# A change to a kernel

A Trainium2 kernel in raw Bass. Each change is traced through the code before it is run; then its result is given, and at the end why.

## The inputs

From the reference program:

~~~python
kernel_name = 'mk_perceiver_d2_seqx_r2_6d8007'
~~~

The reference program's inputs, by name, type and shape:

~~~text
x: float32 [32, 32, 512]
ctx_1024: float32 [32, 257, 512]
L0_xattn_Wq: float32 [512, 512]
L0_xattn_bq: float32 [512]
L0_xattn_Wk: float32 [512, 512]
L0_xattn_bk: float32 [512]
L0_xattn_Wv: float32 [512, 512]
L0_xattn_bv: float32 [512]
L0_attn_ln_gamma: float32 [512]
L0_attn_ln_beta: float32 [512]
L0_attn_w_qkv: float32 [3072, 512]
L0_attn_w_out: float32 [512, 1024]
L0_attn_b_out: float32 [512]
L0_ffn_gate_w: float32 [16, 512]
L0_ffn_gate_bias: float32 [16]
L0_ffn_w1: float32 [16, 256, 512]
L0_ffn_w2: float32 [16, 512, 256]
L0_ffn_w3: float32 [16, 256, 512]
L0_ffn_ws1: float32 [256, 512]
L0_ffn_ws2: float32 [512, 256]
L0_ffn_ws3: float32 [256, 512]
L1_xattn_W_Q: float32 [512, 512]
L1_xattn_b_Q: float32 [512]
L1_xattn_W_K: float32 [512, 512]
L1_xattn_b_K: float32 [512]
L1_xattn_W_V: float32 [512, 512]
L1_xattn_b_V: float32 [512]
L1_xattn_W_O: float32 [512, 512]
L1_xattn_b_O: float32 [512]
L1_attn_wq: float32 [512, 64]
L1_attn_wk: float32 [512, 64]
L1_attn_wv: float32 [512, 64]
L1_attn_fcq_w: float32 [64, 1024]
L1_attn_fcq_b: float32 [1024]
L1_attn_fck_w: float32 [64, 1024]
L1_attn_fck_b: float32 [1024]
L1_attn_fcv_w: float32 [64, 1024]
L1_attn_fcv_b: float32 [1024]
L1_attn_fco_w: float32 [1024, 512]
L1_attn_fco_b: float32 [512]
L1_ffn_w12: float32 [8, 2048, 512]
L1_ffn_w3: float32 [8, 512, 1024]
L1_ffn_gate_w: float32 [8, 512]
~~~

## The kernel

This version passes the check below. Parts that the changes do not touch are left out, as marked.

~~~python
from contextlib import ExitStack
import numpy as np
import concourse.bass as bass
from concourse import mybir
F32 = mybir.dt.float32
F32R = mybir.dt.float32r
U32 = mybir.dt.uint32
ALU = mybir.AluOpType
ACT = mybir.ActivationFunctionType
AX_X = mybir.AxisListType.X
P = 128
B, NQ, D = 32, 32, 512
S = 257
SE = 258
T = B * NQ
NT = T // P
SEQ = P // NQ
DC = D // P
HALF = 512
NHALF = T // HALF
DH = 64
HH = 8
E0, I0, K0 = 16, 256, 4
G0, GK0 = 4, 2
# ... lines 25 to 31 stand in the diff
LN_EPS = 1e-5
F_SIZE, R_SIZE = 74 * 256, 69 * 256
R_CROSS, R_FOLD, F_CROSS = 32 * 256, 37 * 256, 33 * 256
N_SIZE, L_NORM = 3328, 4
class Links:
    def __init__(self, engine, sem):
        self.engine, self.sem, self.done, self.turn, self.k, self.per = engine, sem, 0, 0, 0, 0
    def enter(self, turn, per):
        self.turn, self.per, self.k = turn * per, per, 0
    def leave(self, turns):
        assert self.k == self.per, (self.k, self.per)
        self.done, self.turn, self.k, self.per = self.done + turns * self.per, 0, 0, 0
    def link(self, instruction):
        instruction.then_inc(self.sem, 1)
        self.k += 1
        self.engine.wait_ge(self.sem, self.turn + (self.done + self.k))
        if not self.per:
            self.done, self.k = self.done + 1, 0
class Area:
    def __init__(self, tensor, size, at=0):
        self.tensor, self.size, self.at = tensor, size, at
    def take(self, *shape):
        n = int(np.prod(shape))
        at, self.at = self.at, self.at + n + n % 2
        assert self.at <= self.size, ("arena", self.at, self.size)
        ap = self.tensor[:, at:at + n]
        if len(shape) > 1:
            names = "abcd"[:len(shape)]
            ap = ap.rearrange(f"p ({' '.join(names)}) -> p {' '.join(names)}", **dict(zip(names, shape)))
        return ap
def routed_tiles(layer):
    return ((K0, K1)[layer] * T + (E0, E1)[layer] * (P - 1)) // P
def build(nc, d, out):
    with ExitStack() as ctx:
        def sb(name, shape, dt=F32):
            return ctx.enter_context(nc.sbuf_tensor(name, shape, dt))
        layer_sems = []
        def sem(name):
            layer_sems.append(nc.alloc_semaphore(name=name))
            return layer_sems[-1]
# ... lines 72 to 76 left out
                def _(eng):
                    numbers = sorted(s.num for s in layer_sems)
                    while numbers:
                        n = next((n for n, v in enumerate(numbers) if v != numbers[0] + n), len(numbers))
                        eng.sem_clear(range(numbers[0], numbers[0] + n))
                        numbers = numbers[n:]
# ... lines 83 to 96 left out
        banks = ctx.enter_context(nc.psum_tensor("banks", [P, 8, 512], F32))
        ones, earlier = sb("ones", [P, P], F32R), sb("earlier", [P, P], F32R)
        def mm3(psum, lh, ll, rh, rl, first=True, last=True):
# ... lines 100 to 105 left out
        def row_statistics(eng, sem_added, count, passed, n):
            eng.wait_ge(sem_added, count)
            eng.sem_inc(passed, 1)
            dve.bn_stats(stats[:, n, :], x[:, n, :])
        def layer_norm(tag, affine=None, ahead=None, keep=None):
            f = Area(na, N_SIZE)
            L = 4
            xn = keep or [f.take(D) for _ in range(L)]
# ... lines 114 to 117 left out
            s_xn, s_xa, s_turned, s_hi, s_lo, s_links = (
# ... lines 119 to 133 left out
                def _(eng):
                    if ahead:
                        programs, loads, splits = ahead
                        programs[0](eng, loads)
                @block.gpsimd
                def _(eng):
                    if ahead:
                        programs, loads, splits = ahead
                        programs[2](eng, splits)
# ... lines 143 to 209 left out
                def _(eng):
                    for n in range(NT):
                        wait_normed(eng, n)
                        if n >= L:
                            eng.wait_ge(s_lo, n - L + 1)
                        for c in range(DC):
                            ins = pe.transpose(banks[:, n % L, c * P:(c + 1) * P], xn[n % LX][:, c * P:(c + 1) * P], ident[:])
                        ins.then_inc(s_turned, 1)
        def split_programs(tag, weights, staging):
            s_ld = [sem(f"{tag}_weight{k}") for k in range(len(weights))]
            s_hi = [sem(f"{tag}_high{k}") for k in range(len(weights))]
            s_w = [sem(f"{tag}_split{k}") for k in range(len(weights))]
            slots = len(staging)
# ... lines 223 to 231 left out
            def low(eng, which=range(len(weights))):
                for k in which:
                    hi, lo, _ = weights[k]
# ... lines 235 to 240 left out
        def gain_loads(eng=None):
# ... lines 242 to 247 left out
        def cross_one_head():
# ... lines 249 to 253 left out
            staging = [f.take(DC, D) for _ in range(3)]
# ... lines 255 to 260 left out
            xn = [n_area.take(D) for _ in range(4)]
# ... lines 262 to 274 left out
            s_mom, s_root, s_xn, s_turned, s_hi, s_lo, s_mm, s_out = (
# ... lines 276 to 279 left out
            def load_rows(eng, n, u):
                eng.dma_start(cl[u][0:SEQ, :], d["ctxLast"][bass.ds(SEQ * n, SEQ), :]).then_inc(s_cl[u], 16)
                for j in range(SEQ):
                    eng.dma_start(cn[u][j], d["ctx"][SEQ * n + j, 0:2 * P, :]
                                  .rearrange("(k p) e -> p k e", p=P)).then_inc(s_ctx[u][j], 16)
            jobs = [(h, c) for h in range(NHALF) for c in range(DC)]
            L, MB = 4, 4
# ... lines 287 to 289 left out
            with nc.sbuf_tensor("ra_fold", [P, R_FOLD], F32R) as ra2:
# ... lines 291 to 293 left out
                with nc.Block() as block:
# ... lines 295 to 307 left out
                    def _(eng):
# ... lines 309 to 312 left out
                        pool.affine_select(out=ident[:], in_=ident[:], compare_op=ALU.not_equal, fill=1.0,
                                           base=0, pattern=[[-1, P]], channel_multiplier=1).then_inc(s_id, 1)
# ... lines 315 to 404 left out
                        def turn(n):
                            eng.wait_ge(s_xn, n + 1)
                            if n >= L:
                                eng.wait_ge(s_lo, n - L + 1)
                            for c in range(DC):
                                ins = pe.transpose(banks[:, n % L, c * P:(c + 1) * P], xn[n % L][:, c * P:(c + 1) * P], ident[:])
                            ins.then_inc(s_turned, 1)
# ... lines 412 to 426 left out
            with nc.sbuf_tensor("fa_cross", [P, F_CROSS], F32) as fa2:
# ... lines 428 to 432 left out
                    def _(eng):
                        load_turned(eng, 1, 1)
                        load_rows(eng, 1, 1)
# ... lines 436 to 479 left out
                    def _(eng):
                        gain_loads(eng)
                        with eng.Fori(0, NT // 2 - 1) as i:
                            for u in range(2):
                                n = 2 * i + u
                                eng.wait_ge(s_sc, SEQ * n + 3 * SEQ)
                                load_turned(eng, n + 2, u)
                                eng.wait_ge(s_pv, SEQ * n + 2 * SEQ)
                                load_rows(eng, n + 2, u)
                    @block.gpsimd
                    def _(eng):
                        pool.memset(own, 1.0).then_inc(s_own, 1)
                        eng.wait_ge(s_own, 1)
                        pool.affine_select(out=own, in_=own, compare_op=ALU.is_ge, fill=0.0, base=0,
                                           pattern=[[-NQ, SEQ]], channel_multiplier=1).then_inc(s_own, 1)
                        eng.wait_ge(s_own, 2)
                        pool.affine_select(out=own, in_=own, compare_op=ALU.is_gt, fill=0.0, base=NQ,
                                           pattern=[[NQ, SEQ]], channel_multiplier=-1).then_inc(s_own, 1)
# ... lines 498 to 647 left out
        def self_attention(tag, low_rank):
            scale = float(DH) ** -0.5
            HD = HH * DH
# ... lines 651 to 700 left out
                def _(eng):
                    first_half[1][0](eng)
                    constant_loads(eng)
                @block.gpsimd
                def _(eng):
                    first_half[1][2](eng, (0, 1))
                    constants(eng)
                @block.scalar
                def _(eng):
                    for j, (h, k) in enumerate(jobs):
                        eng.wait_ge(s_mm, j + 1)
                        own = slice(0, DH if k else P)
                        act.activation((rqk, rv)[k][0][own, h * HALF:(h + 1) * HALF], banks[own, j, :],
                                       ACT.Copy).then_inc(s_hi, 1)
                        if j == 0:
                            first_half[1][1](eng, (0, 1))
                @block.vector
                def _(eng):
                    for j, (h, k) in enumerate(jobs):
                        eng.wait_ge(s_hi, j + 1)
                        tok, own = slice(h * HALF, (h + 1) * HALF), slice(0, DH if k else P)
                        dve.tensor_tensor((rqk, rv)[k][1][own, tok], banks[own, j, :],
                                          (rqk, rv)[k][0][own, tok].bitcast(F32), ALU.subtract)
                    wide = ones[DH:P, 0:1].bitcast(F32).to_broadcast([P - DH, T])
                    dve.tensor_copy(rv[0][DH:P, :], wide)
                    dve.tensor_scalar(rv[1][DH:P, :], wide, -1.0, None, ALU.add)
                @block.tensor
                def _(eng):
                    eng.wait_ge(s_w[0], 1)
                    for j, (h, k) in enumerate(jobs):
                        tok = slice(h * HALF, (h + 1) * HALF)
                        for c in range(DC):
                            ins = mm3(banks[:, j, :], w64[0][:, c, k * P:(k + 1) * P], w64[1][:, c, k * P:(k + 1) * P],
                                      xh[:, c, tok], xl[:, c, tok], c == 0, c == DC - 1)
                        ins.then_inc(s_mm, 1)
# ... lines 736 to 771 left out
        def half_of_heads(tag, low_rank, hh, scale, HD, EC, bo, pb, mask, ss, bqc, bkc, rqk, rv, buffers, programs,
# ... lines 773 to 781 left out
            with nc.Block() as block:
                rest = ((2,) if low_rank else (1, 2, 3)) if hh == 0 else None
                @block.sync
                def _(eng):
                    if hh:
                        programs[1][0](eng)
                    elif not low_rank:
                        programs[0](eng, (3,))
                        constant_loads(eng)
                @block.gpsimd
                def _(eng):
                    if hh:
                        programs[1][2](eng)
                    else:
                        if not low_rank:
                            constants(eng)
                        programs[2](eng, rest)
                @block.scalar
                def _(eng):
                    if hh:
                        programs[1][1](eng)
                    else:
                        programs[1](eng, rest)
# ... lines 805 to 816 left out
                def _(eng):
                    for j, (k, e, h) in enumerate(jobs):
                        if j >= NB:
                            eng.wait_ge(s_out, j - NB + 1)
                        cols, tok = slice(e * P, (e + 1) * P), slice(h * HALF, (h + 1) * HALF)
                        eng.wait_ge(s_w[0 if low_rank else k], 1)
                        if low_rank:
                            rows = slice(DH * k, DH * k + DH)
# ... lines 825 to 854 left out
            with nc.Block() as block:
                if hh == 0:
                    @block.sync
                    def _(eng):
                        following[0][0](eng)
                else:
                    @block.sync
                    def _(eng):
                        layer = int(low_rank)
                        for rows in (sorted_rows[layer], y_scratch[layer]):
                            wide = rows.rearrange("(j p) d -> p j d", p=P)
                            eng.dma_start(wide, zeros[:, 0:rows.shape[1]].unsqueeze(1)
                                          .to_broadcast(wide.shape)).then_inc(s_zeroed[layer], 16)
# ... lines 868 to 888 left out
                def _(eng):
# ... lines 890 to 913 left out
                    def blocks(n, u):
                        eng.wait_ge(s_tr, n + 1)
                        for j in range(SEQ):
                            rows = slice(NQ * j, NQ * j + NQ)
# ... lines 918 to 931 left out
                def _(eng):
# ... lines 933 to 960 left out
                    def add(n, u):
# ... lines 962 to 964 left out
                        dve.tensor_tensor(x[:, n, :], banks[:, 4 * u, :], x[:, n, :], ALU.add).then_inc(s_xa, 1)
# ... lines 966 to 981 left out
                def _(eng):
                    eng.sem_inc(s_s, LEAD)
                    eng.sem_inc(s_v, LEAD)
                    eng.sem_inc(s_o, LEAD)
                    def scores(n, u):
                        eng.wait_ge(s_qk, n + 1)
                        eng.sem_inc(s_began, 1)
                        for c in range(EC):
                            for j in range(SEQ):
                                own = slice(NQ * j, NQ * j + NQ)
                                for k in range(2):
                                    rows = slice(DH * k, DH * k + DH)
# ... lines 994 to 1006 left out
                    def p_v(n, u):
                        eng.wait_ge(s_vg, n + 1)
                        eng.wait_ge(s_pb, n + 1)
                        for h in range(HH):
                            rows = slice(DH * (h % 2), DH * (h % 2) + DH)
# ... lines 1012 to 1033 left out
        class Plan:
            def __init__(self, layer):
# ... lines 1036 to 1055 left out
                self.count = f.take(self.routed)
                self.offset = f.take(self.offsets, self.routed)
                E = self.experts
                self.end, self.expert = f.take(E), f.take(E)
                self.tiles, self.before, self.tri, self.ids = f.take(E), f.take(E), f.take(E, E), f.take(E)
# ... lines 1061 to 1066 stand in the diff
                self.sorted = sorted_rows[layer]
            def place(self, n):
                e, q = divmod(n, self.units)
                return (e * self.offsets + q // self.group) % self.groups * self.group * UNIT + q % self.group * UNIT
            def raw(self, n):
                if n < self.preloaded:
                    return self.staging[n], self.s_ld[n], 16
                if n < self.slots:
                    return tails[self.place(n) // UNIT][:, 3 * D:UNIT], self.s_fill[n - self.preloaded], 16
                b, k = (n - self.slots) % self.staged, (n - self.slots) // self.staged
                return self.staging[b], self.s_ld[b], 16 * (k + 1 + (b < self.preloaded))
# ... lines 1078 to 1088 stand in the diff
            tri, tiles, before = plan.tri, plan.tiles, plan.before
            gm, gk = f.take(NT, G0), f.take(NT, G0)
            mx, sm, rank = f.take(NT), f.take(NT), f.take(NT, E)
            first_slot = f.take(NT, E)
# ... lines 1093 to 1098 stand in the diff
            def compare(links, v, n, dst):
                a4, b4 = gt[:, :, 0:n, 0:n], eq[:, :, 0:n, 0:n]
                if n == E:
                    a4, b4 = gt, eq
# ... lines 1103 to 1108 left out
                links.link(dve.tensor_tensor(a4, a4, b4, ALU.add))
                links.link(dve.reduce_sum(dst, a4, AX_X))
            def load_gate(eng, _):
                if layer == 0:
                    eng.dma_start(gbias, d["L0_ffn_gate_bias"].partition_broadcast(P)).then_inc(s_ld, 16)
# ... lines 1114 to 1121 stand in the diff
                    act.activation(gate_high, gate, ACT.Copy).then_inc(s_gate, 1)
            def gate_lows(eng, _):
                pool.memset(gate, 0.0).then_inc(s_clear, 1)
                pool.memset(tri, 1.0).then_inc(s_tri, 1)
                for i in range(plan.offsets):
                    for g in range(plan.groups):
                        e = next(e for e in range(plan.groups) if ((e + plan.first) * plan.offsets + i) % plan.groups == g)
                        pool.memset(plan.rank_offset[:, i, e::plan.groups], float(g * plan.group * UNIT))
                eng.wait_ge(s_tri, 1)
                pool.affine_select(out=tri, in_=tri, compare_op=ALU.is_gt, fill=0.0, base=0,
# ... lines 1132 to 1137 stand in the diff
                eng.wait_ge(s_gate, 1)
                pool.tensor_tensor(gate_low, gate, gate_high.bitcast(F32), ALU.subtract).then_inc(s_gate, 1)
            layer_norm(norm, ahead=((load_gate, gate_highs, gate_lows), (0,), (0,)), keep=plan.xn)
            with nc.Block() as block:
# ... lines 1142 to 1147 stand in the diff
                    act.activation(logits[0:E].rearrange("e (h t) -> e h t", h=NHALF), banks[0:E, 4:4 + NHALF, :],
                                   ACT.Copy).then_inc(s_act, 1)
                    if layer == 0:
# ... lines 1151 to 1157 left out
                def _(eng):
# ... lines 1159 to 1171 left out
                    else:
# ... lines 1173 to 1175 left out
                        dve.tensor_tensor(t1, sel, mx.unsqueeze(2).to_broadcast([P, NT, E]),
                                          ALU.subtract).then_inc(s_in, 1)
                    compare(links, sel, E, rank)
                    dve.tensor_scalar(kept, rank, float(K), None, ALU.is_lt).then_inc(s_kept, 1)
# ... lines 1180 to 1232 left out
        def experts(tag, plan, w, to=None):
            STAGED = plan.staged
            U, R, K, FIRST_TILES = plan.units, plan.slots, plan.choices, plan.shared
            M = U // 2
            E, J = plan.experts, plan.routed
            units = U * plan.ranks
            y_dram = y_scratch[plan.layer]
            tiles = [("shared", t) for t in range(plan.shared)] + [("routed", j) for j in range(plan.routed)]
            TILES = len(tiles)
# ... lines 1242 to 1249 left out
            some, rank, end, nonempty, rank_end = (t.take(E) for _ in range(5))
# ... lines 1251 to 1253 left out
            mine = f.take(2, K)
            gh, gl = ([r.take(DC, P) for _ in range(2)] for _ in range(2))
            s_rows, s_stored = ([sem(f"{tag}_{n}{u}") for u in range(2)] for n in ("rows", "stored"))
            (s_hi, s_split, s_h, s_sg, s_hf, s_ht, s_hh, s_hl, s_y, s_kept, s_added, s_began, s_turned, s_xh, s_xl, s_links) = (
# ... lines 1258 to 1277 stand in the diff
                return tiles[i][0]
            def units_at(n):
                first = 2 * (n - 2) if plan.shared else START + 2 * n
                return [k for k in range(first, first + 2) if START <= k < R]
            def routed_before(i):
                return sum(kind == "routed" for kind, _ in tiles[:i])
            def shared_before(i):
                return sum(kind == "shared" for kind, _ in tiles[:i])
            def y_rows(k, t):
                pool.indirect_dma_start(x[:, t, :], None, y_dram, bass.IndirectOffsetOnAxis(
                    ap=plan.slot.bitcast(U32)[:, k, t:t + 1], axis=0), compute_op=ALU.add).then_inc(s_got[t], 16)
            def wait_stored(eng):
                for u in range(2):
                    eng.wait_ge(s_stored[u], 16 * ((plan.routed + 1 - u) // 2))
            with nc.Block() as block:
# ... lines 1293 to 1299 stand in the diff
                        if n >= R + STAGED:
                            eng.wait_ge(s_split, n - STAGED + 1)
                        elif n >= R and n - R < plan.preloaded:
                            eng.wait_ge(s_split, n - R + 1)
                        plan.load_unit(eng, w, n, e if r < E else E)
                    if to is not None:
                        s_out = sem("x_stored")
                        for half in range(2):
                            own = slice(half * NT // 2, (half + 1) * NT // 2)
                            for t in range(NT)[own]:
                                eng.wait_ge(s_got[t], 16 * K)
                            eng.dma_start(to[:, own, :], x[:, own, :]).then_inc(s_out, 16)
                        eng.wait_ge(s_out, 32)
                @block.gpsimd
                def _(eng):
                    for t in range(NT):
# ... lines 1316 to 1328 stand in the diff
                            eng.wait_ge(s_y, U * FIRST_TILES + q + 1)
                        else:
                            if q == 0 or at is None:
                                at = eng.value_load(plan.end.bitcast(U32)[0:1, e - plan.first:e - plan.first + 1], min_val=0,
                                                    max_val=U * TILES)
                            eng.wait_ge(s_y, at + (q + 1))
                        eng.sem_inc(s_began, 1)
                        pool.tensor_copy(hi, raw).then_inc(s_pair, 1)
                        eng.wait_ge(s_pair, n - R + 1)
                        pool.tensor_tensor(lo, raw, hi.bitcast(F32), ALU.subtract).then_inc(s_split, 1)
                    last = [eng.value_load(plan.stored.bitcast(U32)[0:1, u:u + 1], min_val=16, max_val=16 * J) for u in range(2)]
                    for u in range(2):
                        eng.wait_ge(s_stored[u], last[u])
                        eng.sem_inc(s_began, 1)
                    if plan.shared:
                        eng.wait_ge(s_added, plan.shared)
# ... lines 1345 to 1349 left out
                @block.scalar
                def _(eng):
                    def weights_high(n):
# ... lines 1353 to 1368 stand in the diff
                            eng.wait_ge(s_y, U * i + 2 * U)
                            if j >= 2:
                                eng.wait_ge(s_stored[j % 2], 16 * (j // 2))
                            eng.wait_ge(s_weighed, j + 1)
                            act.activation(ys[j % 2], banks[:, YB + i % 2, :], ACT.Copy,
# ... lines 1374 to 1376 left out
                    def count(i):
# ... lines 1378 to 1381 left out
                    def ready(m, needed):
                        eng.wait_ge(s_split, needed + (2 * m + 2))
                        eng.sem_inc(s_ready, 1)
                    def first_rows():
                        eng.wait_ge(s_tables, 2)
                        eng.wait_ge(plan.s_scattered, 16 * K * NT)
# ... lines 1388 to 1398 stand in the diff
                        for m in range(M):
                            n = M * i + m
                            eng.wait_ge(s_h, n + 1)
                            if n:
                                eng.wait_ge(s_hf, n)
                            act.activation(sg, banks[:, HB + n % 2, :].rearrange("p (u k t) -> p u k t", u=2, k=2)[:, :, 0, :],
                                           ACT.Silu).then_inc(s_sg, 1)
# ... lines 1406 to 1412 stand in the diff
                            if m < M - 1:
                                ready(m + 1, needed)
                            elif i + 1 < TILES:
                                ready(0, ahead)
# ... lines 1417 to 1420 left out
                        needed = ahead
                    keep_y(TILES - 1)
                    wait_stored(eng)
                @block.vector
# ... lines 1425 to 1436 stand in the diff
                        links.link(dve.reduce_sum(rank, pairs, AX_X))
                        links.link(dve.tensor_tensor(pairs, rank.unsqueeze(1).to_broadcast(square),
                                                     plan.ids.unsqueeze(2).to_broadcast(square), ALU.is_equal))
                        links.link(dve.tensor_tensor(pairs, pairs, nonempty.unsqueeze(1).to_broadcast(square), ALU.mult))
# ... lines 1441 to 1444 left out
                        eng.sem_inc(s_tables, 1)
                    def tile_tables(eng):
# ... lines 1447 to 1478 left out
                        eng.sem_inc(s_tables, 1)
                    def weigh_rows(j):
                        eng.wait_ge(s_rows[j % 2], 16 * (j // 2 + 1))
                        if j >= 2:
                            eng.wait_ge(s_weighed, j - 1)
                        row = xt[j % 2]
                        dve.scalar_tensor_tensor(mine[:, j % 2], row[:, D + K:D + 2 * K], plan.number[:, j:j + 1], row[:, D:D + K],
                                                 ALU.is_equal, ALU.mult).then_inc(s_mine, 1)
                        eng.wait_ge(s_mine, j + 1)
                        dve.reduce_sum(plan.slot_weight[:, j:j + 1], mine[:, j % 2], AX_X).then_inc(s_weighed, 1)
                    def rows_low(j):
                        eng.wait_ge(s_xh, j + 1)
                        dve.tensor_tensor(gl[j % 2], chunks(banks[:, XB, :]), gh[j % 2].bitcast(F32),
                                          ALU.subtract).then_inc(s_xl, 1)
                    def add_shared(i):
                        kind, t = tiles[i]
                        if kind == "shared":
                            eng.wait_ge(s_y, U * i + 2 * U)
                            dve.tensor_tensor(x[:, t, :], banks[:, YB + i % 2, :], x[:, t, :], ALU.add).then_inc(s_added, 1)
                    if plan.shared:
                        for n in range(START):
# ... lines 1500 to 1514 stand in the diff
                                eng.wait_ge(s_ht, n)
                            up3 = banks[:, HB + n % 2, :].rearrange("p (u k t) -> p u k t", u=2, k=2)[:, :, 1, :]
                            dve.tensor_tensor(hf, up3, sg, ALU.mult).then_inc(s_hf, 1)
                            eng.wait_ge(s_ht, n + 1)
                            if n:
                                eng.wait_ge(s_y, U + 2 * n)
                            turned = banks[:, TB, 0:2 * P].rearrange("p (u t) -> p u t", u=2)
                            dve.tensor_copy(hh_, turned).then_inc(s_hh, 1)
                            eng.wait_ge(s_hh, n + 1)
                            dve.tensor_tensor(hl, turned, hh_.bitcast(F32), ALU.subtract).then_inc(s_hl, 1)
                            for k in rows_at(i, m):
                                rows_low(k)
                            if m == 0 and i:
                                add_shared(i - 1)
                            for k in units_at(n):
                                weights_low(k)
                            if plan.shared and n == 0:
                                tile_tables(eng)
                    if plan.layer == 0:
                        for t in range(NT):
                            eng.wait_ge(s_got[t], 16 * K)
                            dve.bn_stats(stats[:, t, :], x[:, t, :])
                @block.tensor
                def _(eng):
                    eng.sem_inc(s_y, U)
                    def turn(j):
                        eng.wait_ge(s_rows[j % 2], 16 * (j // 2 + 1))
                        if j:
                            eng.wait_ge(s_xl, j)
# ... lines 1544 to 1549 stand in the diff
                            kind, j = tiles[i]
                            if kind == "shared":
                                self.at = [h % plan.groups * plan.group * UNIT for h in range(plan.offsets)]
                            else:
                                self.at, self.tile = [], j
# ... lines 1555 to 1558 left out
                        def pair(self, m, low, at):
                            base, start = self.at[2 * m // plan.group], 2 * m % plan.group * UNIT
# ... lines 1561 to 1564 left out
                        def part(self, q, low, at, n):
                            base = self.at[q // plan.group]
# ... lines 1567 to 1570 left out
                    def up(i, m, wt, which):
                        kind, j = tiles[i]
                        n = M * i + m
                        if 0 in which:
# ... lines 1575 to 1578 left out
                            eng.wait_ge(s_ready, n + 1)
# ... lines 1580 to 1589 left out
                    def turn_h(n):
                        eng.wait_ge(s_hf, n + 1)
                        if n:
                            eng.wait_ge(s_hl, n)
                        for u in range(2):
                            ins = pe.transpose(banks[:, TB, u * P:(u + 1) * P], hf[:, u, :], ident[:])
                        ins.then_inc(s_ht, 1)
                    def down(i, m, wt):
                        eng.wait_ge(s_hl, M * i + m + 1)
                        if m == 0 and i >= 2:
                            if tiles[i - 2][0] == "routed":
# ... lines 1601 to 1608 left out
                    wts = [Weights(i) for i in range(TILES)]
                    def load_offsets(i, m):
                        if M == 1:
                            if i + 2 < TILES and kind_of(i) == kind_of(i + 2) == "routed":
                                wts[i + 2].load()
# ... lines 1614 to 1623 stand in the diff
                        for m in range(M):
                            n = M * i + m
                            rows = rows_at(i, m)
                            after = (i, m + 1) if m < M - 1 else (i + 1, 0)
                            if i + 1 < TILES and kind_of(i) != kind_of(i + 1):
                                turn_h(n)
                                down(i, m, wt)
                                if rows:
                                    eng.wait_ge(s_tables, 2)
                                    for k in rows:
                                        wts[i + 1 + k].load()
# ... lines 1635 to 1647 left out
        def cross_heads():
# ... lines 1649 to 1656 left out
            staging = [f.take(DC, D) for _ in range(3)]
# ... lines 1658 to 1671 left out
            with nc.Block() as block:
# ... lines 1673 to 1687 left out
                def _(eng):
# ... lines 1689 to 1693 left out
                    pool.affine_select(out=own, in_=own, compare_op=ALU.is_ge, fill=0.0, base=0,
                                       pattern=[[-XD, 4]], channel_multiplier=1).then_inc(s_own, 1)
                    eng.wait_ge(s_own, 2)
                    pool.affine_select(out=own, in_=own, compare_op=ALU.is_gt, fill=0.0, base=XD,
                                       pattern=[[XD, 4]], channel_multiplier=-1).then_inc(s_own, 1)
# ... lines 1699 to 1702 left out
                def _(eng):
                    high(eng, (1, 2, 3))
# ... lines 1705 to 1719 left out
                def _(eng):
                    eng.wait_ge(s_w[0], 1)
                    for j, job in enumerate(jobs):
# ... lines 1723 to 1731 left out
                        else:
                            e, h = job
                            cols, tok = slice(e * P, (e + 1) * P), slice(h * HALF, (h + 1) * HALF)
# ... lines 1735 to 1758 left out
            with nc.Block() as block:
                @block.sync
                def _(eng):
                    with eng.Fori(0, B // 2 - 1) as i:
                        for u in range(2):
                            n = 2 * i + u + 2
                            eng.wait_ge(s_cl, n + 1)
                            eng.dma_start(stg[u][:, :, 0:S], d["ctxT"][n]).then_inc(s_ld[u], 16)
# ... lines 1767 to 1897 left out
                def _(eng):
                    eng.sem_inc(s_vp, 2)
                    eng.sem_inc(s_y, 1)
                    eng.sem_inc(s_sc, LEAD)
                    eng.sem_inc(s_pv, LEAD)
                    def keys_values(m, u, before=None):
# ... lines 1904 to 1907 left out
                        for e in range(DC):
                            if e >= 2:
                                eng.wait_ge(s_k, DC * m + (e - 1))
                            cols = slice(e * P, (e + 1) * P)
# ... lines 1912 to 1917 left out
                        for k in range(2):
                            eng.wait_ge(s_k, DC * m + (k + 3))
                            for c in range(DC):
                                rows = slice(k * P, (k + 1) * P)
# ... lines 1922 to 1924 left out
                    def scores(m, u):
# ... lines 1926 to 1929 left out
                        eng.sem_inc(s_began, 1)
                        for c in range(DC):
                            out = slice(XD * c, XD * c + XD)
                            for i in range(DC):
                                rows = slice(XD * i, XD * i + XD)
# ... lines 1935 to 1937 left out
                    def turn(g, j, after):
# ... lines 1939 to 1953 left out
                    def p_v(g, j):
# ... lines 1955 to 1958 left out
                        for i in range(DC):
                            for k in range(2):
                                for c in range(DC):
                                    own, cols = slice(XD * c, XD * c + XD), slice(i * P + XD * c, i * P + XD * c + XD)
# ... lines 1963 to 1990 left out
        for part in ("AB", "C", "DE", "F"):
            if not set(part) & set(d.get("stages", "ABCDEF")):
                continue
            with ExitStack() as stack:
                def area(name, shape, dt=F32):
# ... lines 1996 to 2015 stand in the diff
                else:
                    xh, xl = (area(name, [P, DC, T], F32R) for name in ("xh", "xl"))
                    fa, na, zeros = area("fa", [P, F_SIZE]), area("na", [P, N_SIZE]), area("zeros", [P, D + 8])
                    if part == "AB":
                        with nc.sbuf_tensor("ra_cross", [P, R_CROSS], F32R) as ra1:
# ... lines 2021 to 2033 left out
                def _(eng):
                    eng.dma_start(stored, x[:]).then_inc(s_out, 16)
                    eng.wait_ge(s_out, 16)
def layouts(i):
    def t(w):
        return np.swapaxes(w, -1, -2)
    def units(up1, up2, down):
        def up(w):
            return w.reshape(-1, P, DC, P).transpose(0, 3, 2, 1)
# ... lines 2043 to 2089 left out
~~~

## The check

Each version is built for the chip and then run in the instruction-level simulator with its race detector on. The run must end, and the outputs must be finite and agree with the reference within bounds. A version can fail by a data race, a semaphore race, a deadlock, NaN or inf, wrong values, a read of memory that it has not written, or a refusal by the build. The simulator fills memory that was never written with NaN and refuses most reads of bytes that still belong to an earlier tile.

## Change 1, to the kernel above

~~~diff
--- before.py
+++ after.py
@@ -25,7 +25,7 @@
 E1, I1, K1 = 8, 1024, 2
 XH, XD = 16, 32
 UNIT = 6 * D
-REST_R, TEMPS, TEMPS_R = 10 * 256, 43 * 256, 5 * 256
+REST_R = 10 * 256
 LEAD = 2
 FAR = 1e30
 MASKED = -3.4028234663852886e38
@@ -1061,6 +1061,8 @@
                 self.numbers, self.rank_offset = f.take(self.routed), f.take(self.offsets, E + 3)
                 self.small = f.take(64)
                 self.preloaded = self.first * U
+                self.early, self.split_early = U, 0 if self.shared else 4
+                self.lane = f.take(P)
                 self.s_ld = [sem(f"e{layer}_loaded{b}") for b in range(S_)]
                 self.s_fill = [sem(f"e{layer}_filled{n}") for n in range(self.preloaded, self.slots)]
                 self.s_zeroed, self.s_scattered = s_zeroed[layer], gather_sem(f"e{layer}_scattered")
@@ -1078,11 +1080,15 @@
             def load_unit(self, eng, w, n, expert):
                 dst, s_landed, _ = self.raw(n)
                 eng.dma_start(dst, w[expert * self.units + n % self.units]).then_inc(s_landed, 16)
+        def ring(plan, n):
+            at = plan.place(n)
+            return weights[:, at:at + 3 * D], weights[:, at + 3 * D:at + UNIT]
         def routing(tag, plan, norm, w):
             layer, E, K, J = plan.layer, plan.experts, plan.choices, plan.routed
             f, r = Area(temps, TEMPS), Area(temps_r, TEMPS_R)
             gate_high, gate_low, kept = r.take(DC, P), r.take(DC, P), r.take(NT, E)
-            gate, gbias = f.take(DC, P), f.take(E)
+            gate = f.take(DC, P) if plan.shared else plan.staging[0][:, 0:DC * P].rearrange("p (c e) -> p c e", c=DC)
+            gbias = f.take(E)
             logits = f.take(T)
             lg, sc, sel, t1 = (f.take(NT, E) for _ in range(4))
             gt, eq = f.take(NT, E, E), f.take(NT, E, E)
@@ -1093,6 +1099,7 @@
             steps, need = f.take(NT), f.take(E, NT)
             choice_slot, choice_weight = f.take(K, NT, E), f.take(K, NT, E)
             slot = f.take(K, NT)
+            s_early = sem(f"{tag}_early_high")
             s_ld, s_tri, s_clear, s_gate, s_mm, s_act, s_in, s_kept, s_links = (
                 sem(f"{tag}_{n}") for n in ("gate", "earlier", "cleared", "gate_split", "products", "activated", "shifted",
                                             "kept", "links"))
@@ -1114,8 +1121,8 @@
                 eng.wait_ge(s_clear, 1)
                 eng.dma_start(gate[:, :, 0:E], d["L0_ffn_gateT" if layer == 0 else "L1_ffn_gateT"]
                               .rearrange("(c p) e -> p c e", p=P)).then_inc(s_ld, 16)
-                for n in range(plan.first * plan.units):
-                    plan.load_unit(eng, w, n, E)
+                for n in range(plan.early):
+                    plan.load_unit(eng, w, n, E if plan.shared else 0)
             def gate_highs(eng, which):
                 if which:
                     eng.wait_ge(s_ld, 32 if layer == 0 else 16)
@@ -1132,6 +1139,7 @@
                                    pattern=[[1, E], [-1, E]], channel_multiplier=0)
                 exact = dict(allow_small_or_imprecise_dtypes=True)
                 pool.iota(steps, [[P, NT]], base=0, channel_multiplier=0, **exact)
+                pool.iota(plan.lane, [[1, P]], base=0, channel_multiplier=0, **exact)
                 pool.iota(plan.ids, [[1, E]], base=0, channel_multiplier=0, **exact)
                 pool.iota(plan.number, [[P, J]], base=0, channel_multiplier=1, **exact)
                 pool.iota(plan.numbers, [[1, J]], base=0, channel_multiplier=0, **exact).then_inc(s_tri, 1)
@@ -1142,6 +1150,15 @@
                 @block.sync
                 def _(eng):
                     eng.wait_ge(plan.s_zeroed, 32)
+                @block.gpsimd
+                def _(eng):
+                    for n in range(plan.split_early):
+                        hi, lo = ring(plan, n)
+                        raw, s_landed, count = plan.raw(n)
+                        eng.wait_ge(s_landed, count)
+                        pool.tensor_copy(hi, raw).then_inc(s_early, 1)
+                        eng.wait_ge(s_early, n + 1)
+                        pool.tensor_tensor(lo, raw, hi.bitcast(F32), ALU.subtract)
                 @block.scalar
                 def _(eng):
                     eng.wait_ge(s_mm, 1)
@@ -1258,20 +1275,19 @@
                 sem(f"{tag}_{n}") for n in ("w_high", "w_split", "h_products", "silu", "h", "h_turned", "h_high", "h_low", "y",
                                             "y_kept", "y_added", "began", "turned", "x_high", "x_low", "pool_links"))
             START = U if plan.shared else 6
-            s_ready = sem(f"{tag}_weights_ready")
+            EARLY = plan.split_early
+            one_hot = plan.staging[0][:, 0:NT * P].rearrange("p (t s) -> p t s", t=NT)
+            s_ready, s_hot = sem(f"{tag}_weights_ready"), sem(f"{tag}_one_hot")
             s_pair, s_tables, s_table_links = (sem(f"{tag}_{n}") for n in ("pool_high", "tables", "table_links"))
             HB, YB, XB, TB = 0, 2, 4, 6
             s_got = [gather_sem(f"{tag}_y_rows{t}") for t in range(NT)]
             s_mine, s_weighed = sem(f"{tag}_slot_weights"), sem(f"{tag}_slots_weighed")
-            def ring(n):
-                at = plan.place(n)
-                return weights[:, at:at + 3 * D], weights[:, at + 3 * D:at + UNIT]
             def rows_at(i, m):
                 ahead = i + 2 if M == 1 else i + 1
                 first = M == 1 and i + 1 < TILES and kind_of(i) == "shared" and kind_of(i + 1) == "routed"
                 if first:
                     return [0, 1]
-                if m != (0 if M == 1 else 1) or ahead >= TILES or tiles[ahead][0] != "routed":
+                if m != (0 if M == 1 else 1 if i else M - 1) or ahead >= TILES or tiles[ahead][0] != "routed":
                     return []
                 return [tiles[ahead][1]] if M > 1 or kind_of(i) == "routed" else []
             def kind_of(i):
@@ -1293,7 +1309,9 @@
                 @block.sync
                 def _(eng):
                     eng.wait_ge(s_tables, 1)
-                    for n in range(plan.preloaded, units):
+                    for n in range(plan.early, units):
+                        if n == R and not plan.shared:
+                            eng.wait_ge(s_turned, 1)
                         r = n // U - plan.first
                         if n % U == 0 and r < E:
                             e = eng.value_load(plan.expert.bitcast(U32)[0:1, r:r + 1], min_val=0, max_val=E - 1)
@@ -1316,13 +1334,15 @@
                         for k in range(K):
                             pool.indirect_dma_start(plan.sorted, bass.IndirectOffsetOnAxis(
                                 ap=plan.slot.bitcast(U32)[:, k, t:t + 1], axis=0), plan.rows[:, t, :], None).then_inc(plan.s_scattered, 16)
+                    if EARLY:
+                        eng.sem_inc(s_split, EARLY)
                     eng.wait_ge(s_tables, 2)
                     eng.wait_ge(s_split, R)
                     eng.sem_inc(s_began, 1)
                     at = None
                     for n in range(R, units):
                         e, q = divmod(n - R, U)
-                        hi, lo = ring(n)
+                        hi, lo = ring(plan, n)
                         raw, s_landed, count = plan.raw(n)
                         eng.wait_ge(s_landed, count)
                         if plan.shared and e == 0:
@@ -1353,16 +1373,18 @@
                         if n < R:
                             raw, s_landed, count = plan.raw(n)
                             eng.wait_ge(s_landed, count)
-                            act.activation(ring(n)[0], raw, ACT.Copy).then_inc(s_hi, 1)
+                            act.activation(ring(plan, n)[0], raw, ACT.Copy).then_inc(s_hi, 1)
                     def load_rows(j):
                         eng.dma_start(xt[j % 2], plan.sorted[j * P:(j + 1) * P, :]).then_inc(s_rows[j % 2], 16)
                     def rows_high(j):
                         if j < plan.routed:
                             eng.wait_ge(s_turned, j + 1)
                             act.activation(gh[j % 2], chunks(banks[:, XB, :]), ACT.Copy).then_inc(s_xh, 1)
-                            if j + 2 < plan.routed:
-                                eng.wait_ge(s_weighed, j + 1)
-                                load_rows(j + 2)
+                            following = [j + 2] if plan.shared or j > 1 else [2, 3] if j else []
+                            for k in following:
+                                if k < plan.routed:
+                                    eng.wait_ge(s_weighed, k - 1)
+                                    load_rows(k)
                     def keep_y(i):
                         kind, j = tiles[i]
                         if kind == "routed":
@@ -1388,11 +1410,11 @@
                         load_rows(0)
                         load_rows(1)
                     act.activation(table[:, 0:1], epst[:], ACT.Silu)
-                    for n in range(START):
+                    for n in range(EARLY, START):
                         weights_high(n)
                     if not plan.shared:
-                        first_rows()
                         rows_high(0)
+                        eng.wait_ge(s_tables, 2)
                     needed = count(0)
                     ready(0, needed)
                     for i, (kind, j) in enumerate(tiles):
@@ -1406,7 +1428,7 @@
                             for k in units_at(n):
                                 weights_high(k)
                             rows = rows_at(i, m)
-                            if plan.shared and 0 in rows:
+                            if plan.shared and 0 in rows or not plan.shared and n == 1:
                                 first_rows()
                             if m == 0 and i + 1 < TILES:
                                 ahead = count(i + 1)
@@ -1425,12 +1447,14 @@
                 def _(eng):
                     def weights_low(n):
                         if n < R:
-                            eng.wait_ge(s_hi, n + 1)
-                            hi, lo = ring(n)
+                            eng.wait_ge(s_hi, n + 1 - EARLY)
+                            hi, lo = ring(plan, n)
                             dve.tensor_tensor(lo, plan.raw(n)[0], hi.bitcast(F32), ALU.subtract).then_inc(s_split, 1)
                     links = Links(eng, s_table_links)
                     def expert_tables(eng):
                         links.link(dve.tensor_scalar(nonempty, plan.tiles, 0.0, None, ALU.is_gt))
+                        if not plan.shared:
+                            links.link(dve.memset(nonempty[:, 0:1], 1.0))
                         square = [P, E, E]
                         links.link(dve.tensor_tensor(pairs, nonempty.unsqueeze(1).to_broadcast(square), plan.tri, ALU.mult))
                         dve.tensor_tensor(end, plan.before, plan.tiles, ALU.add)
@@ -1500,15 +1524,26 @@
                             weights_low(n)
                     expert_tables(eng)
                     if not plan.shared:
+                        for k in range(K):
+                            for t in range(NT):
+                                if k == 0:
+                                    ins = dve.tensor_scalar(one_hot[:, t, :], plan.lane, plan.own_slot[:, k, t:t + 1], None,
+                                                            ALU.is_equal)
+                                else:
+                                    ins = dve.scalar_tensor_tensor(one_hot[:, t, :], plan.lane, plan.own_slot[:, k, t:t + 1],
+                                                                   one_hot[:, t, :], ALU.is_equal, ALU.add)
+                            links.link(ins)
+                        eng.sem_inc(s_hot, 1)
                         tile_tables(eng)
-                        for n in range(START):
+                        rows_low(0)
+                        for n in range(EARLY, START):
                             weights_low(n)
-                        weigh_rows(0)
-                        rows_low(0)
                     for i, (kind, j) in enumerate(tiles):
                         for m in range(M):
                             n = M * i + m
                             for k in rows_at(i, m):
+                                if k == 1 and not plan.shared:
+                                    weigh_rows(0)
                                 weigh_rows(k)
                             eng.wait_ge(s_sg, n + 1)
                             if n:
@@ -1544,6 +1579,14 @@
                         for c in range(DC):
                             cols = slice(c * P, (c + 1) * P)
                             ins = pe.transpose(banks[:, XB, cols], xt[j % 2][:, cols], ident[:])
+                        ins.then_inc(s_turned, 1)
+                    def pick_first():
+                        eng.wait_ge(s_hot, 1)
+                        for c in range(DC):
+                            cols = slice(c * P, (c + 1) * P)
+                            for t in range(NT):
+                                ins = pe.matmul(banks[:, XB, cols], plan.xn[t][:, cols], one_hot[:, t, :], start=t == 0,
+                                                stop=t == NT - 1)
                         ins.then_inc(s_turned, 1)
                     class Weights:
                         def __init__(self, i):
@@ -1614,10 +1657,10 @@
                         elif m and i + 1 < TILES and m - 1 < plan.offsets:
                             wts[i + 1].load()
                     if not plan.shared:
+                        pick_first()
                         eng.wait_ge(s_tables, 2)
                         for _ in range(plan.offsets):
                             wts[0].load()
-                        turn(0)
                     up(0, 0, wts[0], range(DC))
                     for i, (kind, j) in enumerate(tiles):
                         wt = wts[i]
@@ -1996,20 +2039,25 @@
                     return stack.enter_context(nc.sbuf_tensor(f"{name}_{part}", shape, dt))
                 if part in ("C", "F"):
                     REST = (48, 35)[part == "F"] * 256
-                    tails = None
                     rest, rest_r = area("rest", [P, REST]), area("rest_r", [P, REST_R], F32R)
                     plan = Plan(0 if part == "C" else 1)
                     na = plan.small
                     w = d["L0_units" if part == "C" else "L1_units"]
+                    if part == "C":
+                        xh, xl = (area(name, [P, DC, T], F32R) for name in ("xh", "xl"))
+                    with nc.sbuf_tensor(f"weights_{part}", [P, plan.slots * UNIT], F32R) as weights:
+                        pass
+                    kept_early = 0 if part == "C" else plan.early
+                    tails = [area(f"tail{n}", [P, UNIT]) for n in range(kept_early)]
+                    TEMPS, TEMPS_R = ((43 * 256, 5 * 256), (2960, 1088))[part == "F"]
                     with ExitStack() as opening:
-                        xh, xl = ((stack if part == "C" else opening).enter_context(
-                            nc.sbuf_tensor(f"{name}_{part}", [P, DC, T], F32R)) for name in ("xh", "xl"))
+                        if part == "F":
+                            xh, xl = (opening.enter_context(nc.sbuf_tensor(f"{name}_{part}", [P, DC, T], F32R))
+                                      for name in ("xh", "xl"))
                         temps = opening.enter_context(nc.sbuf_tensor(f"temps_{part}", [P, TEMPS], F32))
                         temps_r = opening.enter_context(nc.sbuf_tensor(f"temps_r_{part}", [P, TEMPS_R], F32R))
                         routing("ra" if part == "C" else "rb", plan, "nc" if part == "C" else "nf", w)
-                    with nc.sbuf_tensor(f"weights_{part}", [P, plan.slots * UNIT], F32R) as weights:
-                        pass
-                    tails = [area(f"tail{n}", [P, UNIT]) for n in range(plan.slots)]
+                    tails += [area(f"tail{n}", [P, UNIT]) for n in range(kept_early, plan.slots)]
                     experts("ea" if part == "C" else "eb", plan, w, None if part == "C" else stored)
                     if part == "C":
                         free_semaphores()
~~~

### Trace

1. The hunks in order.
- `TEMPS`, `TEMPS_R` leave the constants.
- `Plan`: `early = U`, `split_early` (0 or 4), and `lane` of 128 words in the rest area.
- `ring(plan, n)` becomes a function outside `experts`. The layer 1 `gate` becomes a view of `plan.staging[0]`.
- New semaphore `s_early`. `load_gate` loads `plan.early` units.
- `gate_lows` adds an iota into `plan.lane`.
- The routing block gains a gpsimd program that splits units 0..3 when `split_early` is 4.
- `experts`: `EARLY`, `one_hot` on `staging[0]`, `s_hot`; `rows_at` uses `M - 1` for tile 0.
- Sync starts at `plan.early` and waits `s_turned` at `n == R`.
- Pool adds `eng.sem_inc(s_split, EARLY)` after its scatters.
- Scalar: `rows_high` loads `[2, 3]` after tile 1; `first_rows` moves to n == 1; the high loop starts at `EARLY`.
- Vector: offset `s_hi` wait, forced `nonempty[:, 0:1]`, one-hot construction, `rows_low(0)` ahead of the low loop, `weigh_rows(0)` moved.
- Tensor: `pick_first` replaces `turn(0)`, into bank XB = 4.
- Part setup: weights and the first tails allocated before the temporaries.

2. Sizes of the temporaries in part F (E = 8, K = 2, NT = 8). The `f` takes are: gbias 8, logits 1024, four of 64 = 256, gt and eq 1024, gm and gk 64, mx/sm/rank 80, first_slot 64, steps and need 72, choices 256, slot 16. The sum is 2864 of 2960. The `r` takes are 512 + 512 + 64 = 1088 of 1088. Both fit.

3. SBUF during the F opening, in bytes per partition: rest 35840, rest_r 10240, eight tails 8 × 12288 = 98304, xh and xl 32768, temps 11840, temps_r 4352, x 16384. The sum is 209728. ident, ones and earlier add 1536. The Trainium skill gives about 208 KiB = 212992 usable. That leaves about 1,600 bytes before the small tensors in left-out lines. The printed part fits; the total cannot be completed. The takes from `rest` are likewise partly left out.

4. Do early units have their memory under the right names? Layer 1 has `self.shared` 0 and reads units 0..7 through `tails[self.place(n) // UNIT][:, 3 * D:UNIT]`. `kept_early` is 8, and those tails exist before `routing` is called. They start where `weights_F` started, since that context is closed just before. `xh`, `xl` and temps lie above tail 7. In part C, `kept_early` is 0 and units 0 and 1 go to staging through `n < self.preloaded`. Closed by `tails = [area(...) for n in range(kept_early)]`.

5. The early split itself: the pool waits on `s_landed`, copies raw into `hi`, waits `s_early >= n + 1`, then writes `lo` over raw. The low half is in-place, and the copy has finished reading by then. The last subtraction has no semaphore, but the block ends before `experts`, as in the self-attention block whose vector writes also carry none. No data race found.

6. Does expert 0 hold the early slots? `load_unit(eng, w, n, 0)` loads expert 0, and `dve.memset(nonempty[:, 0:1], 1.0)` keeps it in rank 0 even with no tokens. In `experts`, sync begins at n = 8: r = 1, `n % U == 0`, so `e` is read before use. For layer 0, n starts at 2 as before. This agrees.

7. The one-hot region. `staging[0]` held the gate, finished in an earlier block. Vector writes 1024 words for k = 0, links on the last, then adds k = 1. `s_hot` rises after that link. `pick_first` waits `s_hot >= 1`. Staging is refilled only by units n >= R, and sync waits `s_turned >= 1` at n == R, which follows the last matmul of `pick_first`. The Trainium skill states that matmuls complete in program order, so one increment covers all 32. Where `plan.own_slot` is written lies in left-out lines.

8. PSUM of `pick_first`: for each c, eight matmuls with `start=t == 0`. The start of column group c clears the written-bits of bank 4, but group c − 1 is finished and its data stays, as the PSUM page of the Trainium skill says. The operands are F32 in SBUF. The output is [feature, slot], the layout that `turn` produced.

9. Is there a cycle at the start of layer 1? Vector: expert_tables, one-hot, `s_hot`, tile_tables, `s_tables` = 2, then `rows_low(0)` waiting `s_xh >= 1`. Tensor: `s_hot`, then `s_turned` = 1. Scalar: highs of units 4 and 5 (`s_hi` = 1, 2), then `rows_high(0)` gives `s_xh`. Vector then runs `weights_low(4)` waiting `s_hi >= 1` and `weights_low(5)` waiting `s_hi >= 2`. No cycle there.

10. Row buffers. Scalar issues rows 0 and 1 at n = 1. `rows_at(0, 3)` is [1], so vector weighs rows 0 and 1 at n = 3 and tensor turns row 1. `rows_high(1)` waits `s_turned >= 2`, then `s_weighed >= 1` before load 2 and `>= 2` before load 3. At tile 1, m = 1, `rows_high(2)` loads 4 after `s_weighed >= 3`. Slots 0 and 1 are free each time.

11. Count of `s_split` in layer 1. Pool adds 4 by `eng.sem_inc(s_split, EARLY)`. Vector adds 1 per unit for 4..R − 1. The total at `eng.wait_ge(s_split, R)` is 4 + (R − 4) = R, so nothing is short.

12. Who may meet each lower wait? `ready` has `eng.wait_ge(s_split, needed + (2 * m + 2))`. `count` is left out; for the first tile the base should be 0, which makes the first waits 2, 4, 6. Before the change, vector alone incremented up to R, and pool joined only after waiting for R, so each value named one increment.

13. Is pool's +4 now ordered with vector's? Pool issues K × NT = 16 scatters and increments with no wait on vector before it. Vector's increments for units 4 and 5 wait on `s_xh` and `s_hi`, neither of which follows pool's increment. So nothing orders them.
- Wait 2: pool's +4 meets it alone, or vector's units 4 and 5 meet it alone.
- Wait 4: pool's +4 meets it.

14. Could an intermediate wait force the order? Scalar reaches `ready(0)` after `s_turned` and `s_tables >= 2`, both driven by vector and tensor. `first_rows` waits on `s_scattered`, whose DMAs pool issues before its increment, and comes only at n = 1; it says nothing about the increment either. No line orders pool's increment before the wait for 2.

15. Is it harmful to data? Units 0..3 were split in an earlier block, so early passage at 2 or 4 reads finished weights. The values are safe, but the wait's meaning is ambiguous, and the check runs with a race detector that treats such a wait as a semaphore race.

16. Weighing: the memory, rows and PSUM steps closed. The remaining space and `own_slot` lines are unprinted. The fault found is `eng.sem_inc(s_split, EARLY)` on the pool, unordered with vector's `.then_inc(s_split, 1)` while scalar waits for a value that either can meet. It stands in the code on every schedule, at the first `ready` of layer 1. A semaphore race is forecast; the chance of a pass rests on the detector tolerating it.

Verdict before the run: it fails with a semaphore race (chance of passing: 36 in 100).

### Result

The version failed with a semaphore race.

~~~text
SemaphoreRace: DVE (I-20351) increments semaphore 184:eb_w_split from 5 to 6 and is not ordered after Activation (I-19175)'s wait for it >= 2, which can be met by Pool (I-18592) (incremented it to 4) and also by this update: on hardware the wait may pass after either.
~~~

## Trying a fix

Step 13 found it: Pool's `eng.sem_inc(s_split, EARLY)` makes 4, and DVE's second unit raises 5 to 6, while Activation waits for 2. One repair is to order both. Issuing the 4 on vector, ahead of its unit increments, does so by program order.

~~~diff
--- before.py
+++ after.py
@@ -1335,6 +1335,4 @@
                             pool.indirect_dma_start(plan.sorted, bass.IndirectOffsetOnAxis(
                                 ap=plan.slot.bitcast(U32)[:, k, t:t + 1], axis=0), plan.rows[:, t, :], None).then_inc(plan.s_scattered, 16)
-                    if EARLY:
-                        eng.sem_inc(s_split, EARLY)
                     eng.wait_ge(s_tables, 2)
                     eng.wait_ge(s_split, R)
@@ -1537,4 +1535,5 @@
                         tile_tables(eng)
                         rows_low(0)
+                        eng.sem_inc(s_split, EARLY)
                         for n in range(EARLY, START):
                             weights_low(n)
~~~

Vector alone now raises `s_split` to 4, then 5 and on to R; pool joins only after its wait for R. Each lower wait is met by a fixed increment, and later ones follow it. The total is unchanged. Scalar gives `s_xh` before its wait for 2, so no cycle arises. The early halves were written in a closed block. A second fault hidden in left-out table or slot lines remains the main risk. Chance of passing: 80 in 100.

The patched version deadlocked.

~~~text
DeadlockException: Deadlock detected!
simulate(): machine quiescent with 5 timeline(s) still parked — deadlock:
  Core 0: PE waits for DVE, DVE waits for PE.
  The program has branches, so an instruction said to be still to come may never run.
  Core 0: PE is stuck at I-21683 (EventSemaphore, just before kernel.py:100): eb_x_low (Sem197) is 1 and must be >= 2. DVE I-20403 (TensorTensor, kernel.py:1513) would add 1, but comes 3 instructions after I-20398, where DVE is stuck; 21 more instructions would add to it.
  Core 0: DVE is stuck at I-20398 (EventSemaphore, just before kernel.py:1556): eb_h_turned (Sem188) is 3 and must be >= 4. PE I-21700 (Matmult, kernel.py:1637) would add 1, but comes 8 instructions after I-21683, where PE is stuck; 88 more instructions would add to it.
[cut]
~~~

### A second try, on top of the first

The race is gone; it hid this deadlock. PE waits for `eb_x_low` >= 2, DVE for `eb_h_turned` >= 4. With M = 4, the changed `rows_at` returns row tile 1 for tile 0 at `M - 1`, so n = 3. There vector waits `s_ht` >= 4 before `rows_low(1)`, which would raise `s_xl` from 1 to 2. PE stands at a product in `mm3`, likely of `up(1, 0)`, with `turn_h(3)` behind it, so each waits for the other. One cure is to have tile 0 lower row tile 1 an iteration earlier. `M - 2` puts it at n = 2, where vector needs only `turn_h(2)`; `first_rows` at n == 1 still loads both rows before. Going back to m = 1 would also give up more of the delay that the change wants.

~~~diff
--- before.py
+++ after.py
@@ -1288,5 +1288,5 @@
                 if first:
                     return [0, 1]
-                if m != (0 if M == 1 else 1 if i else M - 1) or ahead >= TILES or tiles[ahead][0] != "routed":
+                if m != (0 if M == 1 else 1 if i else M - 2) or ahead >= TILES or tiles[ahead][0] != "routed":
                     return []
                 return [tiles[ahead][1]] if M > 1 or kind_of(i) == "routed" else []
~~~

At n = 2 vector weighs rows 0 and 1, scalar and PE turn row tile 1, and `rows_low(1)` raises `s_xl` to 2 before n = 3 begins. The next product is then still one of tile 0, as after m = 1 in later tiles. Layer 0 has M = 1 and is untouched. The risks are the left-out order of PE's row turn and a later fault in row loads or one-hot slots that the deadlock hid. Chance of passing: 80 in 100.

The patched version passed the check.

The run confirms the two patches together, not on a chip; the first alone deadlocked, and the second was not run alone. The first removes the semaphore race, and the second removes the deadlock. Tile 0's row work moves from n = 3 to n = 2, which gives up one step of the delay. "vector needs only `turn_h(2)`" is too narrow: `s_sg` and `s_y` are waited for too. The message shows PE before a product in `mm3`, with the transpose that would raise `eb_h_turned` to 4 behind it; that the product belongs to `up(1, 0)` is inferred, since the lines that order PE's work there are left out. No other printed place needs mending.

## Why change 1 failed

Race: by the rule for a wait for at least a count, an increment that the wait did not count is safe if ordered after the wait, or after the increments that it counted. Here it is ordered after neither. Before the change, Pool incremented only after `eng.wait_ge(s_split, R)`, so vector alone supplied the lower values.

Deadlock: two in-order engines stop for good when each waits for an increment that stands behind the other's wait. Before the change, `rows_at` gave tile 0 its next row tile at m = 1, so its low half was written before vector came to the last step of the tile.

On a chip (not run), harm from the race is unlikely: units 0 to 3 were split in an earlier block, and a value v implies at least v - 4 of vector's units, exactly what is needed; without Pool's add, v implies more. By the code, only the checker objects to the race. The deadlock is a matter of waits and would stop a chip too.

The trace in hindsight. The forecast was right for the first fault, and step 13 decided it. Step 15's remark that values stay safe also holds. The trace missed the second fault: step 10 placed row tile 1 at n = 3 and checked the buffers, but did not set the place of `rows_low(1)` after vector's `s_ht` wait against tensor's next `up`. Step 9 looked for a cycle only at the start of the layer, so step 16 was wrong to count the rows as closed.

Step 3's space doubt is settled, since the build went through. Steps 3, 7, 10 and 12 leaned on left-out lines; the wait for 2 in the message agrees with step 12's base of 0. The patched version leaves the one-hot and early-split lines as they were and passed the check, so no fault of theirs showed in that run.

To carry over. When part of a semaphore's count moves to another engine as a lump increment, check every lower wait on it: if the lump and the other engine's increments can each reach the value, and the increment that the wait did not count is ordered neither after the wait nor after the increments that it counted, this detector rejects it even where the data is already safe. When work moves to a later step of a loop, check in each engine's program order that what the next step consumes is not produced behind a wait that the consumer has yet to serve.
